# A change to a kernel

A Trainium2 kernel in Tile for eight cores. Each change is traced through the code before it is run; then its result is given, and at the end why.

## The inputs

From the reference program:

~~~python
kernel_name = 'mk_seq_postln_d1_jaxref_r4_80aa3b'
~~~

The reference program's inputs, by name, type and shape, before any split over the cores:

~~~text
L0_attn_x: bfloat16 [8, 512, 256]
L0_attn_ln1_w: bfloat16 [256]
L0_attn_ln1_b: bfloat16 [256]
L0_attn_Wqk: bfloat16 [64, 256]
L0_attn_bqk: bfloat16 [64]
L0_attn_Wv: bfloat16 [512, 256]
L0_attn_bv: bfloat16 [512]
L0_attn_Wg: bfloat16 [512, 256]
L0_attn_bg: bfloat16 [512]
L0_attn_Wo: bfloat16 [256, 512]
L0_attn_bo: bfloat16 [256]
L0_attn_ln2_w: bfloat16 [256]
L0_attn_ln2_b: bfloat16 [256]
L0_attn_gamma: bfloat16 [4, 64]
L0_attn_beta: bfloat16 [4, 64]
L0_attn_pos_emb: bfloat16 [65]
L0_ffn_Wfc_s: bfloat16 [256, 1024]
L0_ffn_bfc_s: bfloat16 [1024]
L0_ffn_Wproj_s: bfloat16 [1024, 256]
L0_ffn_bproj_s: bfloat16 [256]
L0_ffn_Wr: bfloat16 [256, 8]
L0_ffn_Wfc: bfloat16 [8, 256, 1024]
L0_ffn_bfc: bfloat16 [8, 1024]
L0_ffn_Wproj: bfloat16 [8, 1024, 256]
L0_ffn_bproj: bfloat16 [8, 256]
~~~

## The kernel

This version passes the check below.

~~~python
import contextlib
import numpy as np
import ml_dtypes
import concourse.bass as bass
from concourse import mybir
from concourse.libnrt import PhysicalAddress, get_dma_mask_from_physical, logical_to_physical_core_id
AF = mybir.ActivationFunctionType
OP = mybir.AluOpType
BF = mybir.dt.bfloat16
F32 = mybir.dt.float32
F16 = mybir.dt.float16
U32 = mybir.dt.uint32
I32 = mybir.dt.int32
E = mybir.EngineType
def _route(arm, rank):
    dst = logical_to_physical_core_id(arm.logical - arm.logical % 8 + rank, arm.node_id_4, trn_type="TRN2")
    return PhysicalAddress.from_phys(dst), get_dma_mask_from_physical(arm.pa.phys, dst)
def _arrivals(arm):
    phys = [logical_to_physical_core_id(arm.logical - arm.logical % 8 + r, arm.node_id_4, trn_type="TRN2") for r in range(8)]
    return sum(bin(get_dma_mask_from_physical(p, phys[0])).count("1") for p in phys[1:])
def input_shard_spec():
    return {"L0_attn_x": (("core_a", "core_b", "hbm"), None, None)}
def _consts():
    P = 128
    r = np.arange(P)
    ident = np.eye(P, dtype=np.float32)
    swap = np.where(r < 64, r, 64 + (r - 64 + 32) % 64)
    perm = np.zeros((P, P), np.float32)
    perm[swap, r] = 1.0
    ff = (r[:, None] % 64 == r[None, :] % 64).astype(np.float32)
    flip = np.zeros((P, P), np.float32)
    flip[r, (r // 64) * 64 + 63 - r % 64] = 1.0
    ones = np.ones((P, P), np.float32)
    ut = (r[:, None] < r[None, :]).astype(np.float32)
    half = 32
    pos = np.arange(512, dtype=np.float32)
    inv = (np.float32(10000.0) ** (-np.arange(half, dtype=np.float32) / np.float32(half))).astype(np.float32)
    sinu = pos[:, None] * inv[None, :]
    sin, cos = np.sin(sinu).T, np.cos(sinu).T
    cs = np.concatenate([cos, cos, -sin, sin], 0)
    one0 = np.zeros((P, P), np.float32)
    one0[0] = 1.0
    cen = np.eye(256, dtype=np.float32) - np.float32(1 / 256)
    cen = np.concatenate([cen[:P], cen[P:]], 1)
    a = np.concatenate([ident, perm, cen], 1).astype(ml_dtypes.bfloat16)
    b = np.concatenate([ff, flip, cs, ones, ut, one0], 1).astype(ml_dtypes.bfloat16)
    iota = np.broadcast_to(np.arange(256)[None], (P, 256))
    aux = np.zeros((P, 4, 4))
    aux[:, :, 0] = r[:, None]
    h = np.concatenate([iota, aux.reshape(P, 16)], 1).astype(np.float16)
    iota8 = np.broadcast_to(np.arange(8)[None], (P, 8))
    slotid = r[:, None] + 128 * (np.arange(8) % 2)[None]
    f = np.concatenate([iota8, slotid], 1).astype(np.float32)
    return a, b, h, f
def kernel(tc, ins, outs):
    nc = tc.nc
    out = outs[0]
    I = {k.replace("L0_attn_", "").replace("L0_ffn_", "f_"): v for k, v in ins.items()}
    cd = [nc.inline_tensor(v, name=f"k_consts{i}") for i, v in enumerate(_consts())]
    rdram = nc.dram_tensor("k_rel", [1, 128], BF)
    V, S, G, T = nc.vector, nc.scalar, nc.gpsimd, nc.tensor
    def row2(ap):
        return ap.rearrange("(r c) -> r c", c=128)
    with (
        tc.sbuf_pool(name="w", bufs=1) as wp,
        tc.sbuf_pool(name="sb", bufs=2) as sb,
        tc.psum_pool(name="ps", bufs=1) as ps,
        contextlib.ExitStack() as es,
    ):
        def W(shape, dt, name):
            return wp.tile(shape, dt, name=name)
        def mm(shape=(128, 512), dt=F32):
            return ps.tile(list(shape), dt, name="mm", tag="mm", bufs=4)
        def tp(shape=(128, 1024), dt=BF):
            return ps.tile(list(shape), dt, name="tp", tag="tp", bufs=2)
        def ac(shape=(128, 2, 256), dt=F32):
            return ps.tile(list(shape), dt, name="ac", tag="ac", bufs=2)
        es.enter_context(tc.manual_schedule())
        vecA = W([32, 128], BF, "vecA")
        V.memset(vecA[:], 0.0)
        lnw = W([32, 128], BF, "lnw")
        V.memset(lnw[:], 0.0)
        S.preload_act_table_set("sqrt_and_others")
        eps = W([128, 1], F32, "eps")
        V.memset(eps[:], 1e-5)
        wu = W([128, 512], BF, "wu")
        V.memset(wu[:], 0.0)
        neghalf = W([128, 4], F32, "neghalf")
        G.memset(neghalf[:], -0.5)
        brow = W([128, 512], BF, "brow")
        G.memset(brow[:], 0.0)
        q, q2, q3 = nc.sync, nc.scalar, nc.gpsimd
        x = W([128, 4, 256], BF, "x")
        ca = W([128, 768], BF, "ca")
        pe = W([1, 65], BF, "pe")
        wqk = W([128, 256], BF, "wqk")
        wv = W([128, 4, 256], BF, "wv")
        wg = W([128, 4, 256], BF, "wg")
        wo = W([128, 2, 512], BF, "wo")
        w2 = W([128, 256], BF, "w2")
        cb = W([128, 1152], BF, "cb")
        xs = I["x"][0].rearrange("(c p) d -> p c d", p=128)
        q.dma_start(out=x[:, 0:2, :], in_=xs[:, 0:2, :])
        q2.dma_start(out=x[:, 2:4, :], in_=xs[:, 2:4, :])
        q.dma_start(out=ca[:], in_=cd[0][:, :])
        q2.dma_start(out=lnw[0:2], in_=row2(I["ln1_w"]))
        q2.dma_start(out=lnw[2:4], in_=row2(I["ln1_b"]))
        q3.dma_start(out=w2[:], in_=I["ln2_w"][None, :].to_broadcast([128, 256]))
        q3.dma_start(out=pe[:], in_=I["pos_emb"][None, :])
        q.dma_start(out=wqk[:], in_=bass.AP(tensor=I["Wqk"], offset=0, ap=[[0, 2], [256, 64], [1, 256]]))
        q2.dma_start(out=vecA[0:1, 0:64], in_=I["bqk"][None, :])
        q.dma_start(out=wo[:], in_=I["Wo"].rearrange("(c p) d -> p c d", p=128))
        q.dma_start(out=vecA[1:5, 0:64], in_=I["gamma"][:, :])
        q.dma_start(out=vecA[5:9, 0:64], in_=I["beta"][:, :])
        ident, perm, cen = ca[:, 0:128], ca[:, 128:256], ca[:, 256:768].rearrange("p (k d) -> p k d", k=2)
        q.dma_start(out=wv[:], in_=I["Wv"].rearrange("(c p) d -> p c d", p=128))
        q.dma_start(out=vecA[17:19], in_=row2(I["bo"]))
        q.dma_start(out=vecA[13:17], in_=row2(I["bg"]))
        q.dma_start(out=wg[:], in_=I["Wg"].rearrange("(c p) d -> p c d", p=128))
        bvb = W([128, 512], BF, "bvb")
        q.dma_start(out=bvb[:], in_=I["bv"][None, :].to_broadcast([128, 512]))
        q.dma_start(out=cb[:], in_=cd[1][:, :])
        ff, flip, cs = cb[:, 0:128], cb[:, 128:256], cb[:, 256:768]
        ones, ut, one0 = cb[:, 768:896], cb[:, 896:1024], cb[:, 1024:1152]
        b2 = W([128, 256], BF, "b2")
        rel = W([1, 128], BF, "rel")
        vecB = W([88, 128], BF, "vecB")
        late = [lambda: q.dma_start(out=b2[:], in_=I["ln2_b"][None, :].to_broadcast([128, 256]))]
        q.dma_start(out=vecB[64:72], in_=row2(I["f_bfc_s"]))
        q.dma_start(out=vecB[0:64], in_=I["f_bfc"].rearrange("e (r c) -> (e r) c", c=128))
        q.dma_start(out=vecB[72:88], in_=I["f_bproj"].rearrange("e (r c) -> (e r) c", c=128))
        bps = W([128, 256], BF, "bps")
        q.dma_start(out=bps[:], in_=I["f_bproj_s"][None, :].to_broadcast([128, 256]))
        wr = W([128, 2, 8], BF, "wr")
        late[0]()
        q.dma_start(out=wr[:], in_=I["f_Wr"].rearrange("(c p) e -> p c e", p=128))
        ch = W([128, 272], F16, "ch")
        cf = W([128, 16], F32, "cf")
        iota, iotat, aux = ch[:, 0:256], ch[:, 0:128], ch[:, 256:272].rearrange("p (c a) -> p c a", c=4)
        iota8, slotid = cf[:, 0:8], cf[:, 8:16]
        every = [W([128, 8, 512], BF, f"every{h}") for h in range(2)]
        vg = W([128, 8, 512], BF, "vg")
        xga = W([128, 2, 4, 384], BF, "xga")
        yTa = W([128, 2, 4, 384], BF, "yTa")
        yte = [W([128, 2, 512], BF, f"yte{i}") for i in range(3)]
        def bn(c, src, st, mv):
            V.bn_stats(st[:, c, :], src)
            V.bn_aggr(mv[:, c, :], st[:, c, :])
        def rstd(mv, cs_):
            n = cs_.stop - cs_.start
            rs = sb.tile([128, n], F32, name="rs", bufs=8)
            G.tensor_scalar(rs[:], mv[:, cs_, 1], 1e-5, None, OP.add)
            G.tensor_tensor(rs[:], rs[:], neghalf[:, 0:n], OP.pow)
            return rs
        def sd(mv, cs_):
            n = cs_.stop - cs_.start
            r = sb.tile([128, n], F32, name="sd", bufs=8)
            S.activation(r[:], mv[:, cs_, 1], AF.Sqrt, bias=eps[:])
            return r
        def recip(r):
            V.reciprocal(r[:], r[:])
            return r
        def transp(dst, blocks, idn, eng):
            t = tp()
            for n, b in enumerate(blocks):
                T.transpose(t[:, 128 * n : 128 * n + 128], b, ident if idn is None else idn)
            eng(dst, t[:, : 128 * len(blocks)])
        def flat(t):
            return t[:].rearrange("p a b -> p (a b)")
        def warm(n):
            p = mm()
            for _ in range(n):
                T.matmul(p[:], wu[:, 0:128], wu[:], start=True, stop=True)
        warm(10)
        st = W([128, 4, 6], F32, "st1")
        mv = W([128, 4, 2], F32, "mv1")
        xn = W([128, 4, 256], BF, "xn")
        sds = []
        for h in range(2):
            for c in (2 * h, 2 * h + 1):
                bn(c, x[:, c, :], st, mv)
            sds.append(sd(mv, slice(2 * h, 2 * h + 2)))
        S.preload_act_table_set("silu_and_others")
        G.tensor_copy(rel[:], pe[:, 32:33].to_broadcast([1, 128]))
        G.tensor_copy(rel[:, 63:96], pe[:, 0:33])
        G.tensor_copy(rel[:, 31:63], pe[:, 32:0:-1])
        hank = W([128, 64], BF, "hank")
        wfc, wpj = [], []
        srcs = [(I["f_Wfc_s"], I["f_Wproj_s"])] + [(I["f_Wfc"][e], I["f_Wproj"][e]) for e in range(8)]
        for e in range(9):
            a = W([128, 2, 1024], BF, f"wfc{e}")
            if e == 0:
                q.dma_start(out=rdram[0:1, 0:128], in_=rel[:, 0:128])
            q.dma_start(out=a[:], in_=srcs[e][0].rearrange("(c p) h -> p c h", p=128))
            if e == 0:
                q.dma_start(out=hank[:], in_=bass.AP(tensor=rdram, offset=0, ap=[[0, 2], [1, 64], [1, 64]]))
                q.dma_start(out=cf[:], in_=cd[3][:, :])
                q.dma_start(out=ch[:], in_=cd[2][:, :])
            b = W([128, 8, 256], BF, f"wpj{e}")
            q.dma_start(out=b[:], in_=srcs[e][1].rearrange("(c p) h -> p c h", p=128))
            wfc.append(a)
            wpj.append(b)
        woT, woW = W([128, 4, 256], BF, "woT"), W([128, 4, 256], BF, "woW")
        def wot(jj):
            p = mm((128, 2, 256))
            for j in (2 * jj, 2 * jj + 1):
                for k in range(2):
                    T.matmul(p[:, j % 2, :], wo[:, k, 128 * j : 128 * j + 128], cen[:, k, :], start=k == 0, stop=k == 1)
            return p
        wqkT = W([128, 2, 128], BF, "wqkT")
        xT = W([128, 2, 512], BF, "xT")
        xtp = [ac((128, 512), BF) for k in range(2)]
        def xnorm(c):
            V.tensor_scalar(xn[:, c, :], x[:, c, :], mv[:, c, 0:1], sds[c // 2][:, c % 2 : c % 2 + 1], OP.subtract, OP.mult)
            for k in range(2):
                T.transpose(xtp[k][:, 128 * c : 128 * c + 128], xn[:, c, 128 * k : 128 * k + 128], ident)
        cL = W([128, 32], F32, "cL")
        t = tp()
        T.transpose(t[:, 0:32], lnw[:], ident[0:32, 0:32])
        tq = tp()
        for k in range(2):
            T.transpose(tq[:, 128 * k : 128 * k + 128], wqk[:, 128 * k : 128 * k + 128], perm)
        recip(sds[0])
        xnorm(0)
        xnorm(1)
        recip(sds[1])
        warm(2)
        xnorm(2)
        xnorm(3)
        V.tensor_copy(cL[:], t[:, 0:32])
        V.tensor_copy(flat(wqkT), tq[:, 0:256])
        V.tensor_scalar(xT[:, 0, :], xtp[0][:], cL[:, 0:1], cL[:, 2:3], OP.mult, OP.add)
        V.tensor_copy(vecA[0:9, 64:96], vecA[0:9, 32:64])
        V.tensor_copy(vecA[0:9, 96:128], vecA[0:9, 0:32])
        S.activation(xT[:, 1, :], xtp[1][:], AF.Identity, scale=cL[:, 1:2], bias=cL[:, 3:4])
        wop = [wot(0)]
        u_ps = ac((128, 512))
        for k in range(2):
            T.matmul(u_ps[:], wqkT[:, k, :], xT[:, k, :], start=k == 0, stop=k == 1)
        cA = W([128, 32], F32, "cA")
        t = tp()
        T.transpose(t[:, 0:32], vecA[:], ident[0:32, 0:32])
        V.tensor_copy(cA[:], t[:, 0:32])
        wvT = W([128, 2, 512], BF, "wvT")
        transp(flat(wvT), [wv[:, j, 128 * k : 128 * k + 128] for k in range(2) for j in range(4)], None, V.tensor_copy)
        u = W([128, 512], BF, "u")
        S.activation(u[:], u_ps[:], AF.Silu, bias=cA[:, 0:1])
        wgT = W([128, 2, 512], BF, "wgT")
        transp(flat(wgT), [wg[:, j, 128 * k : 128 * k + 128] for k in range(2) for j in range(4)], None, S.copy)
        bob = W([128, 2], BF, "bob")
        G.tensor_copy(bob[:], cA[:, 17:19])
        TT = {}
        def head(h, eng=V):
            tt = W([128, 512], BF, f"T{h}")
            eng.tensor_scalar(tt[:], u[:], cA[:, 1 + h : 2 + h], cA[:, 5 + h : 6 + h], OP.mult, OP.add)
            eng.tensor_tensor(tt[:], tt[:], cs, OP.mult)
            TT[h] = tt
        v = vg[:, 0:4, :]
        gT = vg[:, 4:8, :]
        def val(c):
            p = mm()
            for k in range(2):
                T.matmul(p[:], xT[:, k, 128 * c : 128 * c + 128], wvT[:, k, :], start=k == 0, stop=k == 1)
            return p
        def val2(c, p):
            vb = sb.tile([128, 512], F32, name="vb")
            V.tensor_tensor(vb[:], p[:], bvb[:], OP.add)
            S.activation(v[:, c, :], vb[:], AF.Silu)
        def gate(j):
            p = mm()
            for k in range(2):
                T.matmul(p[:], wgT[:, k, 128 * j : 128 * j + 128], xT[:, k, :], start=k == 0, stop=k == 1)
            S.activation(gT[:, j, :], p[:], AF.Silu, bias=cA[:, 13 + j : 14 + j])
        head(2)
        head(1, G)
        bias = W([128, 128], F32, "bias")
        G.memset(bias[:], -1e30)
        vp = [val(0), val(1)]
        kf = W([128, 512], BF, "kf")
        kfp = ac((128, 512))
        T.matmul(kfp[:], ff, TT[2][:], start=True, stop=True)
        S.copy(kf[:], kfp[:])
        val2(0, vp[0])
        head(3)
        S.copy(woT[:, 0:2, :], wop[0][:])
        wop.append(wot(1))
        bop = tp((128, 256), F32)
        for k in range(2):
            T.matmul(bop[0:1, :], bob[:, k : k + 1], cen[:, k, :], start=k == 0, stop=k == 1)
        S.copy(brow[0:1, 0:256], bop[0:1, :])
        G.tensor_tensor(brow[0:1, 256:512], brow[0:1, 0:256], w2[0:1, :], OP.mult)
        vp.append(val(2))
        lk = W([128, 4, 128], BF, "lk")
        aos = {}
        def ln_bias(c, pool):
            aos[c] = pool((128, 256), F32)
            T.matmul(aos[c][:], one0, brow[:, 0:256], start=True, stop=False)
        p = mm()
        for c in range(4):
            s_ = slice(128 * c, 128 * c + 128)
            T.matmul(p[:, s_], TT[3][:, s_], ff, start=True, stop=True)
        val2(1, vp[1])
        S.copy(flat(lk), p[:])
        vp.append(val(3))
        ln_bias(0, ac)
        ln_bias(1, ac)
        head(0)
        S.copy(woT[:, 2:4, :], wop[1][:])
        w2b = w2[:, None, :].to_broadcast([128, 2, 256])
        G.tensor_tensor(woW[:, 0:2, :], woT[:, 0:2, :], w2b, OP.mult)
        G.tensor_tensor(woW[:, 2:4, :], woT[:, 2:4, :], w2b, OP.mult)
        val2(2, vp[2])
        val2(3, vp[3])
        gate(0)
        bp = tp((128, 64), F32)
        T.matmul(bp[:], flip, hank[:], start=True, stop=True)
        V.tensor_copy(bias[0:64, 0:64], bp[0:64])
        V.tensor_copy(bias[64:128, 64:128], bp[64:128])
        p = mm()
        for c in range(4):
            s_ = slice(128 * c, 128 * c + 128)
            T.matmul(p[:, s_], kf[:, s_], TT[0][:, s_], start=True, stop=True)
        z = W([128, 4, 128], F32, "z")
        V.scalar_tensor_tensor(z[:], p[:].rearrange("p (a b) -> p a b", a=4), 1.0 / 64, bias[:, None, :].to_broadcast([128, 4, 128]), OP.mult, OP.add)
        at = W([128, 4, 128], BF, "at")
        V.scalar_tensor_tensor(at[:], z[:], 0.0, z[:], OP.max, OP.mult)
        gate(1)
        kvp = mm()
        for c in range(4):
            T.matmul(kvp[:], lk[:, c, :], v[:, c, :], start=c == 0, stop=c == 3)
        kv = W([128, 512], BF, "kv")
        S.mul(kv[:], kvp[:], 1.0 / 512)
        gate(2)
        gate(3)
        t = tp()
        T.transpose(t[:, 0:88], vecB[:], ident[0:88, 0:88])
        cB = W([128, 88], F32, "cB")
        S.copy(cB[:], t[:, 0:88])
        S.preload_act_table_set("sqrt_and_others")
        gd = W([128, 4, 512], BF, "gd")
        def attend(h):
            s_ = slice(256 * h, 256 * h + 256)
            for jj in range(2):
                p = mm((128, 2, 256))
                for i in range(2):
                    j = 2 * jj + i
                    T.matmul(p[:, i, :], kv[:, 128 * j : 128 * j + 128], TT[1][:, s_], start=True, stop=False)
                    for c in range(2):
                        T.matmul(p[:, i, 128 * c : 128 * c + 128], v[:, 2 * h + c, 128 * j : 128 * j + 128], at[:, 2 * h + c, :], start=False, stop=c == 1)
                V.tensor_tensor(gd[:, 2 * jj : 2 * jj + 2, s_], p[:], gT[:, 2 * jj : 2 * jj + 2, s_], OP.mult)
        xb = W([128, 4, 256], F32, "xb")
        G.tensor_tensor(xb[:], x[:], b2[:, None, :].to_broadcast([128, 4, 256]), OP.add)
        G.memset(xga[:, :, :, 256:384], 0.0)
        for t in yte:
            G.memset(t[:], 0.0)
        x2 = wv
        x2T = wvT
        y1 = W([128, 4, 256], F32, "y1")
        sq = W([128, 256], F32, "sq")
        mv2 = W([128, 4, 2], F32, "mv2")
        st3, mv3 = W([128, 4, 6], F32, "st3"), W([128, 4, 2], F32, "mv3")
        rsq, rs3, aoc = [None] * 4, [None] * 2, [None] * 4
        def outproj(c):
            for j in range(4):
                T.matmul(aos[c][:], gd[:, j, 128 * c : 128 * c + 128], woT[:, j, :], start=False, stop=j == 3)
            S.activation(sq[:], aos[c][:], AF.Square, scale=1.0 / 16, accum_out=mv2[:, c, 1:2])
            rsq[c] = sd(mv2, slice(c, c + 1))
        def weighted(c, pool):
            ao = aoc[c] = pool((128, 256), F32)
            T.matmul(ao[:], one0, brow[:, 256:512], start=True, stop=False)
            for j in range(4):
                T.matmul(ao[:], gd[:, j, 128 * c : 128 * c + 128], woW[:, j, :], start=False, stop=j == 3)
        def resid1(c, ready=False):
            if not ready:
                recip(rsq[c])
            V.scalar_tensor_tensor(y1[:, c, :], aoc[c][:], rsq[c][:], xb[:, c, :], OP.mult, OP.add)
        def aggr(h):
            for c in (2 * h, 2 * h + 1):
                V.bn_aggr(mv3[:, c, :], st3[:, c, :])
            rs3[h] = sd(mv3, slice(2 * h, 2 * h + 2))
        def norm(c):
            V.tensor_scalar(x2[:, c, :], y1[:, c, :], mv3[:, c, 0:1], rs3[c // 2][:, c % 2 : c % 2 + 1], OP.subtract, OP.mult)
        def x2t(h):
            t = tp((128, 2, 256))
            for i in range(2):
                for k in range(2):
                    T.transpose(t[:, k, 128 * i : 128 * i + 128], x2[:, 2 * h + i, 128 * k : 128 * k + 128], ident)
            return t
        def x2t_copy(h, t, eng=V.tensor_copy):
            eng(x2T[:, :, 256 * h : 256 * h + 256], t[:])
        def norm_act(h):
            recip(rs3[h])
            nb = sb.tile([128, 2], F32, name="nb")
            V.scalar_tensor_tensor(nb[:], mv3[:, 2 * h : 2 * h + 2, 0], -1.0, rs3[h][:], OP.mult, OP.mult)
            for c in (2 * h, 2 * h + 1):
                S.activation(x2[:, c, :], y1[:, c, :], AF.Identity, scale=rs3[h][:, c % 2 : c % 2 + 1], bias=nb[:, c % 2 : c % 2 + 1])
        hs = every[0]
        def logits(h):
            for c in (2 * h, 2 * h + 1):
                for k in range(2):
                    T.matmul(lg[h][:, c % 2, :], x2T[:, k, 128 * c : 128 * c + 128], wr[:, k, :], start=k == 0, stop=k == 1)
        def shared_fc(j, h):
            s_ = slice(0, 512) if h == 2 else slice(256 * h, 256 * h + 256)
            p = mm((128, s_.stop - s_.start))
            for k in range(2):
                T.matmul(p[:], wfc[0][:, k, 128 * j : 128 * j + 128], x2T[:, k, s_], start=k == 0, stop=k == 1)
            S.activation(hs[:, j, s_], p[:], AF.Gelu_apprx_tanh, bias=cB[:, 64 + j : 65 + j])
        attend(0)
        attend(1)
        for c in (0, 1):
            outproj(c)
            weighted(c, tp)
            resid1(c)
            V.bn_stats(st3[:, c, :], y1[:, c, :])
        for c in (2, 3):
            ln_bias(c, mm)
            outproj(c)
        aggr(0)
        for c in (2, 3):
            weighted(c, mm)
        warm(4)
        resid1(2)
        recip(rsq[3])
        norm_act(0)
        resid1(3, True)
        V.bn_stats(st3[:, 2, :], y1[:, 2, :])
        V.bn_stats(st3[:, 3, :], y1[:, 3, :])
        aggr(1)
        S.preload_act_table_set("gelu_apprx_tanh_and_others")
        lg = [ac((128, 2, 8)) for h in range(2)]
        x2t_copy(0, x2t(0))
        warm(2)
        recip(rs3[1])
        norm(2)
        norm(3)
        logits(0)
        shared_fc(0, 0)
        shared_fc(1, 0)
        x2b = x
        G.tensor_tensor(x2b[:], x2[:], bps[:, None, :].to_broadcast([128, 4, 256]), OP.add)
        mx = W([128, 4, 8], F32, "mx")
        mi = W([128, 4, 8], U32, "mi")
        def top(h):
            for c in (2 * h, 2 * h + 1):
                V.max(mx[:, c, :], lg[h][:, c % 2, :])
            for c in (2 * h, 2 * h + 1):
                V.max_index(mi[:, c, :], mx[:, c, :], lg[h][:, c % 2, :])
        xt1 = x2t(1)
        shared_fc(2, 0)
        shared_fc(3, 0)
        top(0)
        x2t_copy(1, xt1)
        logits(1)
        top(1)
        for j in range(4, 6):
            shared_fc(j, 2)
        ef = W([128, 4, 2], F32, "ef")
        V.tensor_copy(ef[:], mi[:, :, 0:2])
        i8 = iota8[:, None, None, :].to_broadcast([128, 4, 2, 8])
        eb = ef[:, :, :, None].to_broadcast([128, 4, 2, 8])
        mk = W([128, 2, 4, 2, 8], BF, "mk")
        V.tensor_tensor(mk[:, 0], i8, eb, OP.is_equal)
        V.tensor_tensor(mk[:, 1], i8, eb, OP.is_gt)
        sel = W([128, 2, 4, 8], BF, "sel")
        mkf = mk[:].rearrange("p t c i e -> p (t c) i e")
        V.tensor_tensor(sel[:].rearrange("p t c e -> p (t c) e"), mkf[:, :, 0, :], mkf[:, :, 1, :], OP.add)
        d = W([128, 4], F32, "d")
        V.tensor_tensor(d[:], mx[:, :, 0], mx[:, :, 1], OP.subtract)
        th = W([128, 4], F32, "th")
        S.activation(th[:], d[:], AF.Tanh, scale=0.5)
        rk = tp((128, 12, 8), F32)
        for c in range(4):
            T.matmul(rk[:, 2 * c : 2 * c + 2, :], ones, sel[:, 1, c, None, :].to_broadcast([128, 2, 8]), start=c == 0, stop=False, skip_group_check=True)
            T.matmul(rk[:, 8 + c : 12, :], ones, sel[:, 0, c, None, :].to_broadcast([128, 4 - c, 8]), start=False, stop=False, skip_group_check=True)
        for c in range(4):
            T.matmul(rk[:, 2 * c + 1, :], ut, sel[:, 0, c, :], start=False, stop=c == 3, skip_group_check=True)
        rk4 = rk[:, 0:8, :].rearrange("p (c a) e -> p c a e", a=2)
        tmp = W([128, 4, 2, 8], F32, "tmp")
        V.tensor_tensor(tmp[:], mk[:, 0], rk4[:, :, 1, None, :].to_broadcast([128, 4, 2, 8]), OP.mult)
        sl = W([128, 4, 2], F32, "sl")
        V.tensor_reduce(sl[:], tmp[:], axis=mybir.AxisListType.X, op=OP.add)
        G.tensor_copy(aux[:, :, 1], sl[:, :, 0])
        G.tensor_copy(aux[:, :, 2], th[:])
        G.tensor_scalar(aux[:, :, 3], th[:], -0.5, 0.5, OP.mult, OP.add)
        Pm = every[1][:].rearrange("p (c a) f -> p c (a f)", a=2).bitcast(F16)
        pa = [sb.tile([128, 256], F16, name="pa", bufs=4) for c in range(4)]
        for j in range(6, 8):
            shared_fc(j, 2)
        for j in range(4):
            shared_fc(j, 1)
        cnt = W([1, 74], I32, "cnt")
        cv = cnt[:, 0:64].rearrange("p (e a) -> p e a", e=8)
        def regs(a, b, engines, lo, hi, why):
            _, vv = nc.values_load_multi_w_load_instructions(cnt[0:1, a:b], engines=engines, min_val=lo, max_val=hi, skip_runtime_bounds_check_because=why)
            return list(vv)
        pairs = "counts of at most 512 tokens, clamped to at least 1 on the device"
        place = "sums of the counts of at most 256 pairs"
        before = "counts of at most 384 tokens"
        half = "counts of at most 256 tokens, clamped to at least 1 on the device"
        rest = "the last expert has at most 128 of a chunk's 256 pairs, so its slots start at 128 or later"
        eng_of = {E.PE: T, E.Activation: S, E.DVE: V}
        def shapes(engine):
            eng = eng_of[engine]
            for b in range(0, 8, 4):
                vals = [[(1, n)] for n in regs(64 + b, 68 + b, (engine,), 1, 512, pairs)]
                if b:
                    vals[3].append((256, 2))
                eng.move_shape([eng.shape_register(b + e) for e in range(4)], vals)
            eng.move_shape([eng.shape_register(8 + h) for h in range(2)], [[(1, n)] for n in regs(72, 74, (engine,), 1, 256, half)])
        def onehot(c, i):
            V.tensor_scalar((Pm[:, c, 0:256] if i else pa[c][:]), iota, sl[:, c, i : i + 1], None, OP.is_equal)
        onehot(0, 0)
        onehot(0, 1)
        V.tensor_copy(cv[:, :, 0:4], rk4[0:1, :, 0, :].rearrange("p c e -> p e c"))
        V.tensor_copy(cv[:, :, 4:8], rk[0:1, 8:12, :].rearrange("p c e -> p e c"))
        V.tensor_scalar(cnt[:, 64:72], rk[0:1, 11, :], 1.0, None, OP.max)
        V.tensor_scalar(cv[:, 7, 0:4], rk4[0:1, :, 0, 7], -128.0, None, OP.add)
        V.tensor_tensor(cnt[:, 73:74], cv[:, 7, 7:8], cv[:, 7, 5:6], OP.subtract)
        V.tensor_copy(cnt[:, 72:73], cv[:, 7, 5:6])
        V.scalar_tensor_tensor(cv[:, 7, 6:7], cv[:, 7, 6:7], 256.0, cv[:, 7, 5:6], OP.add, OP.subtract)
        V.tensor_scalar(cnt[:, 72:74], cnt[:, 72:74], 1.0, None, OP.max)
        V.tensor_tensor(cnt[:, 71:72], cnt[:, 72:73], cnt[:, 73:74], OP.max)
        shapes(E.Activation)
        for c in range(4):
            if c < 3:
                onehot(c + 1, 0)
            V.tensor_tensor(Pm[:, c, 0:256], Pm[:, c, 0:256], pa[c][:], OP.add)
            if c < 3:
                onehot(c + 1, 1)
        acc = [ac() for h in range(2)]
        for h in range(2):
            T.matmul(acc[h][:], ident, x2b[:, h::2, :], start=True, stop=False, skip_group_check=True)
        def shared_proj(c):
            for j in range(8):
                yield T.matmul(acc[c % 2][:, c // 2, :], hs[:, j, 128 * c : 128 * c + 128], wpj[0][:, j, :], start=False, stop=False, skip_group_check=True)
        filler = (m for c in range(4) for m in shared_proj(c))
        for _ in range(8):
            next(filler)
        gp = [[mm((128, 2, 256)) for k in range(2)] for h in range(2)]
        for h in range(2):
            for c in (2 * h, 2 * h + 1):
                for k in range(2):
                    T.matmul(gp[h][k][:, c % 2, :], x2[:, c, 128 * k : 128 * k + 128], Pm[:, c, 0:256], start=c % 2 == 0, stop=True, skip_group_check=True)
        for _ in range(8):
            next(filler)
        shapes(E.PE)
        dve = (E.DVE,)
        off, pre = [None] * 8, [None] * 8
        def places(e):
            off[e] = regs(8 * e, 8 * e + 4, dve, 0, 128, rest) if e == 7 else regs(8 * e, 8 * e + 4, dve, 0, 256, place)
            pre[e] = [0] + regs(8 * e + 4, 8 * e + 7, dve, 0, 384, before)
        places(0)
        for k in range(2):
            S.copy(xga[:, k, 0:2, 0:256], gp[0][k][:])
        for k in range(2):
            (S.copy if k else V.tensor_copy)(xga[:, k, 2:4, 0:256], gp[1][k][:])
        tc.no_sync_barrier()
        ax_ps = tp((128, 8, 4), F32)
        for b in range(8):
            T.matmul(ax_ps[:, b, :], Pm[:, b // 2, 128 * (b % 2) : 128 * (b % 2) + 128], aux[:, b // 2, :], start=True, stop=True)
        ax = W([128, 8, 4], F32, "ax")
        xge, hTs, pp = [None] * 8, [None] * 8, [None] * 8
        def part(buf, e, c):
            return (buf[:, :, c, 128:384] if e == 7 else buf[:, :, c, :])[:, :, bass.ds(off[e][c], 128)]
        def within(t, e, c):
            o = 256 * (c // 2) if c % 2 == 0 and (e == 7 or c == 0) else bass.ds(pre[e][c], 128)
            return t[:, :, o : o + 128] if isinstance(o, int) else t[:, :, o]
        def fetch(e, cs_=range(4)):
            if xge[e] is None:
                xge[e] = sb.tile([128, 2, 512], BF, name="xge", bufs=3)
            for c in cs_:
                V.tensor_copy(within(xge[e], e, c), part(xga, e, c))
        def fc(e, j):
            pr, ar = T.shape_register(e), S.shape_register(e)
            if j == 0:
                hTs[e] = sb.tile([128, 8, 512], BF, name="hT")
            p = mm((128, 2, 256) if e == 7 else (128, 512))
            def split(t):
                return t.rearrange("p (h n) -> p h n", h=2) if e == 7 else t
            for k in range(2):
                T.matmul(p[:].shape_from_register(pr), wfc[1 + e][:, k, 128 * j : 128 * j + 128], split(xge[e][:, k, 0:512]).shape_from_register(pr), start=k == 0, stop=k == 1)
            S.activation(split(hTs[e][:, j, :]).shape_from_register(ar), p[:].shape_from_register(ar), AF.Gelu_apprx_tanh, bias=cB[:, 8 * e + j : 8 * e + j + 1])
        def proj_last(h):
            pr = T.shape_register(8 + h)
            t = [mm((128, 256)) for k in range(2)]
            for k in range(2):
                for j in range(8):
                    T.matmul(t[k][:].shape_from_register(pr), wpj[8][:, j, 128 * k : 128 * k + 128], hTs[7][:, j, 256 * h : 256 * h + 256].shape_from_register(pr), start=j == 0, stop=j == 7)
            return t
        def proj(e, j):
            pr = T.shape_register(e)
            if pp[e] is None:
                pp[e] = [tp((128, 512), F32) for k in range(2)]
            for k in range(2):
                T.matmul(pp[e][k][:].shape_from_register(pr), wpj[1 + e][:, j, 128 * k : 128 * k + 128], hTs[e][:, j, :].shape_from_register(pr), start=j == 0, stop=j == 7)
        def collect(e):
            dr, ar = V.shape_register(e), S.shape_register(e)
            dst = yte[e % 3]
            for k in range(2):
                b = cB[:, 72 + 2 * e + k : 73 + 2 * e + k]
                if e == 6 and k:
                    S.activation(dst[:, k, 0:512].shape_from_register(ar), pp[e][k][:].shape_from_register(ar), AF.Identity, bias=b)
                else:
                    V.tensor_scalar(dst[:, k, 0:512].shape_from_register(dr), pp[e][k][:].shape_from_register(dr), b, None, OP.add)
            for c in range(4 if e < 6 else 0):
                scatter(e, (c,))
                if e + 3 < 8:
                    fetch(e + 3, (c,))
        def scatter(e, cs_):
            for c in cs_:
                V.tensor_copy(part(yTa, e, c), within(yte[e % 3], e, c))
        def evac_last(t, h, k, eng):
            r = eng.shape_register(8 + h)
            d, p, b = yte[1][:, k, 256 * h : 256 * h + 256].shape_from_register(r), t[k][:].shape_from_register(r), cB[:, 86 + k : 87 + k]
            if eng is S:
                S.activation(d, p, AF.Identity, bias=b)
            else:
                V.tensor_scalar(d, p, b, None, OP.add)
        fetch(0)
        V.tensor_copy(ax[:], ax_ps[:])
        gt = W([128, 8], F32, "gt")
        V.tensor_tensor(gt[:], ax[:, :, 1], slotid, OP.is_equal)
        V.tensor_tensor(gt[:], gt[:], ax[:, :, 2], OP.mult)
        V.tensor_tensor(gt[:], gt[:], ax[:, :, 3], OP.add)
        Gm = vg
        for e in (1, 2):
            places(e)
            fetch(e)
        shapes(E.DVE)
        places(3)
        for j in range(8):
            fc(0, j)
            for _ in range(2):
                next(filler, None)
        def expert(e):
            for j in range(12):
                if e < 7 and j < 8:
                    fc(e + 1, j)
                if j > 3:
                    proj(e, j - 4)
                if e == 0:
                    next(filler, None)
            G.tensor_scalar(Gm[:, e, 0:128], iotat, ax[:, e, 0:1], gt[:, e : e + 1], OP.is_equal, OP.mult)
            collect(e)
            if e + 4 < 8:
                places(e + 4)
        y = gd[:].rearrange("p a (b d) -> p (a b) d", d=256)
        def back(blocks, pool, eng):
            n = len(blocks)
            t = pool((128, 256 * n), BF)
            for i, b in enumerate(blocks):
                for k in range(2):
                    T.transpose(t[:, 256 * i + 128 * k : 256 * i + 128 * k + 128], yTa[:, k, b // 2, 128 * (b % 2) : 128 * (b % 2) + 128], ident)
            d = y[:, blocks[0], :] if n == 1 else y[:, blocks[0] : blocks[1] + 1 : blocks[1] - blocks[0], :]
            eng(d, t[:] if n == 1 else t[:].rearrange("p (b d) -> p b d", b=n))
        def combine_mm(c):
            h, i = c // 2, c % 2
            for b in range(2 * c, 2 * c + 2):
                T.matmul(acc[i][:, h, :], Gm[:, b, 0:128], y[:, b, :], start=False, stop=b % 2 == 1, skip_group_check=True)
        def last():
            t0, t1 = proj_last(0), proj_last(1)
            G.tensor_scalar(Gm[:, 7, 0:128], iotat, ax[:, 7, 0:1], gt[:, 7:8], OP.is_equal, OP.mult)
            evac_last(t0, 0, 0, V)
            S.preload_act_table_set("sqrt_and_others")
            scatter(6, (0, 1))
            evac_last(t0, 0, 1, V)
            scatter(6, (2,))
            scatter(7, (0, 1))
            scatter(6, (3,))
            back((0, 2), tp, S.copy)
            back((1,), mm, V.tensor_copy)
            back((3,), mm, V.tensor_copy)
            evac_last(t1, 1, 0, V)
            return t1
        expert(0)
        cc = es.enter_context(tc.collective(replica_groups=[list(range(8))], shared_outs=[t[:] for t in every], sems=4))
        for e in range(1, 7):
            expert(e)
        t1 = last()
        mine = [W([128, 256], BF, f"mine{c}") for c in range(4)]
        st4, mv4 = W([128, 4, 6], F32, "st4"), W([128, 4, 2], F32, "mv4")
        rs4 = [None] * 4
        def stat(c, part=None):
            if part != 1:
                V.bn_stats(st4[:, c, :], acc[c % 2][:, c // 2, :])
            if part != 0:
                V.bn_aggr(mv4[:, c, :], st4[:, c, :])
                rs4[c] = sd(mv4, slice(c, c + 1))
        def send(c):
            recip(rs4[c])
            V.tensor_scalar(mine[c][:], acc[c % 2][:, c // 2, :], mv4[:, c, 0:1], rs4[c][:], OP.subtract, OP.mult)
            rows = out[:, 128 * c : 128 * c + 128, :].rearrange("r p d -> p r d")
            dst = every[c // 2][:, :, 256 * (c % 2) : 256 * (c % 2) + 256]
            for arm in tc.SwitchCoreId([E.Pool, E.SP]):
                rank = arm.logical % 8
                if rank:
                    pa, mask = _route(arm, 0)
                    cc.remote_dma(dst[:, rank, :], mine[c][:], remote_sem=cc.sems[c], pid=pa.pnc, routing_id=pa.rid, dma_engine_mask=mask)
                else:
                    if c == 0:
                        cc.wait_entry_barrier(synchronizes=[t[:] for t in every])
                    nc.sync.dma_start(out=rows[:, 0], in_=mine[c][:])
                    cc.wait_inc(cc.sems[c], _arrivals(arm), acquire=[dst])
                    nc.sync.dma_start(out=rows[:, 1:8], in_=dst[:, 1:8, :])
        for c in range(2):
            combine_mm(c)
        stat(0, 0)
        evac_last(t1, 1, 1, V)
        stat(0, 1)
        scatter(7, (2, 3))
        back((4, 6), tp, S.copy)
        stat(1, 0)
        back((5, 7), mm, S.copy)
        send(0)
        stat(1, 1)
        combine_mm(2)
        send(1)
        combine_mm(3)
        stat(2)
        stat(3)
        send(2)
        send(3)
~~~

## The check

Each version is built for the chip and then run in the instruction-level simulator with its race detector on. The run must end, and the outputs must be finite and agree with the reference within bounds. A version can fail by a data race, a semaphore race, a deadlock, NaN or inf, wrong values, a read of memory that it has not written, or a refusal by the build. The simulator fills memory that was never written with NaN and refuses most reads of bytes that still belong to an earlier tile. Tile gives a tile its slot at its first write; tiles of one tag take their slots in the order in which the code first writes them, while other ready work may be reordered; a deadlock over slots is found when the kernel is built.

## Change 1, to the kernel above

~~~diff
--- before.py
+++ after.py
@@ -630,16 +630,15 @@
         places(3)
         for j in range(8):
             fc(0, j)
-            for _ in range(2):
-                next(filler, None)
+            next(filler, None)
         def expert(e):
             for j in range(12):
                 if e < 7 and j < 8:
                     fc(e + 1, j)
                 if j > 3:
                     proj(e, j - 4)
-                if e == 0:
-                    next(filler, None)
+                if 0 < e < 5 and j in (1, 3):
+                    next(filler)
             G.tensor_scalar(Gm[:, e, 0:128], iotat, ax[:, e, 0:1], gt[:, e : e + 1], OP.is_equal, OP.mult)
             collect(e)
             if e + 4 < 8:
@@ -662,21 +661,22 @@
             G.tensor_scalar(Gm[:, 7, 0:128], iotat, ax[:, 7, 0:1], gt[:, 7:8], OP.is_equal, OP.mult)
             evac_last(t0, 0, 0, V)
             S.preload_act_table_set("sqrt_and_others")
-            scatter(6, (0, 1))
+            scatter(6, (0,))
             evac_last(t0, 0, 1, V)
-            scatter(6, (2,))
+            scatter(6, (1,))
             scatter(7, (0, 1))
-            scatter(6, (3,))
-            back((0, 2), tp, S.copy)
+            scatter(6, (2, 3))
+            back((0,), tp, S.copy)
+            back((2,), tp, S.copy)
             back((1,), mm, V.tensor_copy)
             back((3,), mm, V.tensor_copy)
             evac_last(t1, 1, 0, V)
-            return t1
+            evac_last(t1, 1, 1, V)
         expert(0)
         cc = es.enter_context(tc.collective(replica_groups=[list(range(8))], shared_outs=[t[:] for t in every], sems=4))
         for e in range(1, 7):
             expert(e)
-        t1 = last()
+        last()
         mine = [W([128, 256], BF, f"mine{c}") for c in range(4)]
         st4, mv4 = W([128, 4, 6], F32, "st4"), W([128, 4, 2], F32, "mv4")
         rs4 = [None] * 4
@@ -687,7 +687,6 @@
                 V.bn_aggr(mv4[:, c, :], st4[:, c, :])
                 rs4[c] = sd(mv4, slice(c, c + 1))
         def send(c):
-            recip(rs4[c])
             V.tensor_scalar(mine[c][:], acc[c % 2][:, c // 2, :], mv4[:, c, 0:1], rs4[c][:], OP.subtract, OP.mult)
             rows = out[:, 128 * c : 128 * c + 128, :].rearrange("r p d -> p r d")
             dst = every[c // 2][:, :, 256 * (c % 2) : 256 * (c % 2) + 256]
@@ -704,19 +703,25 @@
                     nc.sync.dma_start(out=rows[:, 1:8], in_=dst[:, 1:8, :])
         for c in range(2):
             combine_mm(c)
+        back((4, 6), tp, S.copy)
         stat(0, 0)
-        evac_last(t1, 1, 1, V)
+        scatter(7, (2,))
         stat(0, 1)
-        scatter(7, (2, 3))
-        back((4, 6), tp, S.copy)
         stat(1, 0)
+        scatter(7, (3,))
+        recip(rs4[0])
+        stat(1, 1)
         back((5, 7), mm, S.copy)
         send(0)
-        stat(1, 1)
+        recip(rs4[1])
         combine_mm(2)
         send(1)
         combine_mm(3)
-        stat(2)
-        stat(3)
+        stat(2, 0)
+        stat(2, 1)
+        stat(3, 0)
+        recip(rs4[2])
+        stat(3, 1)
         send(2)
+        recip(rs4[3])
         send(3)
~~~

### Trace

1. Hunks in order.
 - fc(0) loop: one `next(filler, None)` per j instead of two.
 - `expert(e)`: the e == 0 filler becomes `next(filler)` for e = 1..4 at j = 1 and 3. It touches `acc` (tag ac), `hs` and `wpj[0]`.
 - `last()`: scatters of expert 6 are split and reordered on `yTa`; `back((0, 2), tp)` becomes two single-block calls; `evac_last(t1, 1, 1, V)` moves in and the return value goes.
 - `send`: `recip(rs4[c])` leaves it.
 - Tail: `back((4, 6))` goes ahead of `scatter(7, (2,))` and `scatter(7, (3,))`; the stats are split; four explicit `recip` calls are added.

2. Does the filler run dry or stop short? `shared_proj` yields 8 matmuls for each of 4 chunks, 32 in all. Two `for _ in range(8)` loops take 16. Before the change, the fc(0) loop took 16 more, so the e == 0 call was already a no-op. Now fc(0) takes 8 (total 24), and experts 1 to 4 take 2 each, 8 in all (total 32). The 32nd strict `next(filler)` still returns an item, so no StopIteration is raised and no product is lost. By chunk: c = 0 and c = 1 in the two early loops, c = 2 in the fc(0) loop, c = 3 in experts 1 to 4.

3. Is the accumulation in `acc` still sound? `acc[h]` is opened by the ident matmul with start=True over the full 2 KiB bank. Later matmuls use start=False. Chunk 3 adds to `acc[1][:, 1, :]` during experts 1 to 4, and `combine_mm(3)` comes much later. TensorE matmuls start and complete in program order, so the sum is complete by then.

4. What do the moved matmuls read? `hs[:, j, 128 * c : 128 * c + 128]` with `hs = every[0]`. For c = 3 this is `every[0][:, j, 384:512]`, j = 0..7. Expert 1 reads j = 0 and 1, expert 2 reads j = 2 and 3, expert 3 reads 4 and 5, expert 4 reads 6 and 7.

5. Who else uses `every[0]`? The order is `expert(0)`, then `cc = es.enter_context(tc.collective(... shared_outs=[t[:] for t in every], sems=4))`, then experts 1 to 6. So the eight reads now lie after the collective is entered with those very tiles as shared outputs. In the earlier version all 32 filler matmuls came before that line, and `Pm`, the use of `every[1]`, is last read by the `ax_ps` matmuls, also before it.

6. Which remote writes hit those bytes? In `send(1)`, `dst = every[0][:, :, 256:512]`, and ranks 1 to 7 issue `cc.remote_dma(dst[:, rank, :], ...)` to rank 0. So rank r writes `every[0][:, r, 256:512]` on core 0. It overlaps the read of `hs[:, r, 384:512]` for r = 1..7. For instance, rank 7 writes row 7 columns 256:512, while core 0's expert 4 reads row 7 columns 384:512.

7. Does anything order core 0's read before a peer's write? Cores run independent streams, so core 0's program order says nothing to rank 7. The only thing a peer can learn from core 0 before sending is its readiness, given by entering the collective with `shared_outs`. That covers accesses made before entry: `expert(0)` and earlier. `cc.wait_inc(cc.sems[c], ...)` orders arrivals before core 0's later store from `dst`; it runs in the opposite direction.

8. Could `cc.wait_entry_barrier(synchronizes=...)` in `send(0)` close it? It is called in the branch for rank 0 only, and it is a wait: core 0 learns that peers have entered. The printed senders contain no wait on anything core 0 does after its experts 1 to 4. The body of the collective is not printed; if readiness were announced only at that wait, the reads would be covered. As written, the tiles are handed over at the enter line, so the reads stand unordered against the writes.

9. `last()`: is expert order kept per chunk? Expert 6 must write before expert 7 in each chunk. Chunks 0 and 1: `scatter(6, (0,))`, `scatter(6, (1,))`, then `scatter(7, (0, 1))`. Chunks 2 and 3: `scatter(6, (2, 3))`, then the tail's `scatter(7, ...)`. Order holds.

10. May `back((4, 6))` precede `scatter(7, (2,))` and `(3,)`? Blocks 4 and 6 read columns 0:128 of chunks 2 and 3. `part(yTa, 7, c)` starts from `buf[:, :, c, 128:384]`, so expert 7 writes only column 128 upward. Blocks 5 and 7 read 128:256 and are transposed after both scatters. That suspicion closes on the `128:384` slice.

11. Slots. Tag tp, 2 buffers: `back((0,))`, `back((2,))`, `back((4, 6))` follow `pp[6]`; each earlier tile is read out by a copy written earlier. Tag mm, 4 buffers: t0 and t1 fill four, and `back((1,))`, `back((3,))` reuse those of t0, evacuated earlier by both `evac_last(t0, ...)`. `back((5, 7), mm)` follows both t1 evacuations. No cycle. For n == 1, `y[:, b, :]` and `t[:]` are both [128, 256].

12. Reciprocals: `recip(rs4[0])` follows `stat(0, 1)` and precedes `send(0)`; 1, 2 and 3 likewise, once each. `yte[1]` in `evac_last(t1, 1, 1)` writes columns 256:512 for k = 1 before the scatters of chunks 2 and 3 read them.

13. Weighing: counts, slots, scatter order and statistics all close. What remains is `hs` read on core 0 after `every[0]` was offered to peers. A timely run would give right values, since the sends come late, but a race detector judges ordering. The forecast is a data race between the shared-expert matmuls of experts 1 to 4 and the remote writes of `send(1)`. The remaining doubt is where the unprinted collective signals readiness, or whether the build itself objects.

Verdict before the run: it fails with a data race (chance of passing: 19 in 100).

### Result

The version failed with a data race.

~~~text
concourse.bass_interp.WorkerRaceCondition: Worker process crashed during simulation: 1 (exit code 1)
Worker 1 raised bass_rust.RaceCondition: Multi-core race on every0_159: prior op issued by core 0, current op issued by core 2 (detected on core 0)
WRITE(every0_159) without proper synchronization with prior op READ(every0_159) which is core 0 PE instruction #667, but this WRITE is only synchronized with core 0 PE instructions through #526.
Prior Instruction I-4846 :  PE Ldweights in=[dt.bfloat16@every0_159_set+1408:[[4096, 128], [1, 128]]] tile_size=(128, 128) tile_position=(0, 0)  layer=timed_kernel
Current Instruction I-2292 :  PL RemoteDMAHostgenTriggerAnt wait:S[monotonic_255]>=R[Pool_monotonic_255_cnt] out=[dt.bfloat16@every0_159_set+1280:[[4096, 128], [1, 256]]] in=[dt.bfloat16@mine1_1541_set:[[256, 128], [1, 256]]] local_sem_update=SyncUpdate(sync_type='semaphore', id=131, ant_name='DMAHOSTGEN2_88', update_mode='sem-add-imm', update_value=16, update_reg=None) dma_engine_masks=[65535] alu_ops=[0] n_srcs=[1] n_dsts=[1] dst_core_ids=[4] dst_routing_ids=[0] dst_write_sems=[102] dst_write_sem_names=['collective_1_88'] src_core_ids=[256] src_read_sems=[256] src_read_sem_names=['']  layer= [cut]
Prior Instruction Traceback:
File "kernel.py", line 678, in kernel
expert(e)
File "kernel.py", line 641, in expert
next(filler)
File "kernel.py", line 536, in <genexpr>
filler = (m for c in range(4) for m in shared_proj(c))
File "kernel.py", line 535, in shared_proj
yield T.matmul(acc[c % 2][:, c // 2, :], hs[:, j, 128 * c : 128 * c + 128], wpj[0][:, j, :], start=False, stop=False, skip_group_check=True)
~~~

## Trying a fix

Steps 4 to 7 found it. Prior PE #667 reads `every0` from 1408 = 2 * 512 + 384, expert 2's `hs`; core 2's write starts at 1280 = 2 * 512 + 256, in `send(1)`. Only PE through #526 is ordered. Entry must follow expert 4's reads.

~~~diff
--- before.py
+++ after.py
@@ -674,6 +674,8 @@
             evac_last(t1, 1, 1, V)
         expert(0)
+        for e in range(1, 5):
+            expert(e)
         cc = es.enter_context(tc.collective(replica_groups=[list(range(8))], shared_outs=[t[:] for t in every], sems=4))
-        for e in range(1, 7):
+        for e in range(5, 7):
             expert(e)
         last()
~~~

All 32 filler matmuls now precede the entry that offers `every`, so readiness covers every `hs` read; `Pm` was already finished. No space or count changes. The entry may hold Pool for expert 4's matmuls, but these need nothing that Pool does later, so no cycle forms. The remaining risk is a fault in the reordered tail hidden by this race; its slots and scatter order close, so passing is likely. Chance of passing: 91 in 100.

The patched version passed the check.

The pass confirms that entering the collective after expert 4 orders the late `hs` reads before the peers' writes, which overlap seven of the eight (no peer writes row 0); the patched version was not run on a chip. It cures the fault and keeps the spread filler. It gives up the early entry: readiness now comes four experts later. Taking the last products before the old entry would also mend it, but undo that spread. No run tested the tail's hunks alone.

## Why change 1 failed

The rule, from the message and the code: where a peer waits on nothing that the owner does later, its write into a shared tile is ordered only after the owner's accesses to that tile before it gave the tile over at the collective's entry. Before change 1 all 32 products were issued ahead of that entry, which protected these reads.

On a chip no harm is shown: the printed code sends after experts 5 and 6, `last()` and two layer-norm chunks on every core, but no wait guarantees that margin, so a core 0 that runs late enough could still be reading; not run.

The trace in hindsight. The forecast was right. Steps 5 to 7 decided it, and they hold. The result settles step 8's doubt: the handover at entry did not cover the late reads. The recount of step 2 holds: 16 + 8 + 8 = 32 products. The patched version passed with the reordered tail kept, which agrees with steps 9 to 12.

To carry over. When work is moved across the entry of a collective, check whether it reads or writes, under any alias, a tile listed in `shared_outs`, since peers' writes are ordered only after the owner's accesses before that entry, unless the peers wait on something that the owner does after the moved work.
